# A change to a kernel

A Trainium2 kernel in Tile. Each change is traced through the code before it is run; then its result is given, and at the end why.

## The inputs

From the reference program:

~~~python
kernel_name = 'mk_xattn_ffn_d4_seqx_r8_f1ecb8'
~~~

The reference program's inputs, by name, type and shape:

~~~text
x: float32 [16, 64, 512]
ctx_4096: float32 [16, 64, 512]
L0_xattn_Wq: float32 [64, 64]
L0_xattn_bq: float32 [64]
L0_xattn_Wk: float32 [64, 64]
L0_xattn_bk: float32 [64]
L0_xattn_Wv: float32 [64, 64]
L0_xattn_bv: float32 [64]
L0_xattn_Wo: float32 [64, 64]
L0_xattn_bo: float32 [64]
L0_ffn_w_gate: float32 [256, 512]
L0_ffn_s_wgate: float32 [256]
L0_ffn_w_up: float32 [256, 512]
L0_ffn_s_wup: float32 [256]
L0_ffn_w_down: float32 [512, 256]
L0_ffn_s_wdown: float32 [512]
L0_ffn_inv_gate: float32 [512]
L0_ffn_inv_up: float32 [512]
L0_ffn_inv_inter: float32 [256]
L1_xattn_Wq: float32 [512, 4096]
L1_xattn_Wk: float32 [512, 1024]
L1_xattn_Wv: float32 [512, 1024]
L1_xattn_Wo: float32 [4096, 512]
L1_xattn_q_norm_w: float32 [128]
L1_xattn_k_norm_w: float32 [128]
L1_ffn_weight: float32 [512, 512]
L1_ffn_bias: float32 [512]
L2_xattn_Wq: float32 [512, 512]
L2_xattn_Wk: float32 [512, 128]
L2_xattn_Wv: float32 [512, 128]
L2_xattn_Wo: float32 [512, 512]
L2_ffn_A: float32 [64, 16, 512]
L2_ffn_B: float32 [64, 512, 16]
L2_ffn_Wr: float32 [64, 512]
L3_xattn_Wq: float32 [1536, 512]
L3_xattn_Wk: float32 [384, 512]
L3_xattn_Wv: float32 [384, 512]
L3_xattn_Wo: float32 [512, 1536]
L3_ffn_weight_q3: int32 [8192, 32]
L3_ffn_weight_ranges: float16 [8192, 2]
L3_ffn_bias: float16 [512]
~~~

## The kernel

This version passes the check below.

~~~python
from contextlib import ExitStack
import concourse.bass as bass
import concourse.tile as tile
from concourse import mybir
from concourse._compat import with_exitstack
from concourse.masks import make_identity
F32 = mybir.dt.float32
F16 = mybir.dt.float16
BF16 = mybir.dt.bfloat16
I32 = mybir.dt.int32
U32 = mybir.dt.uint32
AF = mybir.ActivationFunctionType
ALU = mybir.AluOpType
AX = mybir.AxisListType
P = 128
B, S, D = 16, 64, 512
NTOK = B * S
NT = NTOK // P
NC = D // P
LN_EPS = 1e-5
MAGIC = 12582912.0
LOWEST = -3.4e38
W_LEN = 5376
def bc(ap, axis, n):
    a = ap.unsqueeze(axis)
    shape = list(a.shape)
    shape[axis] = n
    return a.to_broadcast(shape)
def windows(ap, first, n_win, length):
    return bass.AP(
        tensor=ap.tensor,
        offset=ap.offset + first,
        ap=[list(ap.ap[0]), [1, n_win], [1, length]],
    )
PAGE = 2048
class Block:
    def __init__(self, ctx, tc):
        self.tc, self.nc = tc, tc.nc
        nc = self.nc
        self.ctx = ctx
        self.const = ctx.enter_context(tc.tile_pool(name="const", bufs=1))
        self.psum = ctx.enter_context(
            tc.tile_pool(name="psum", bufs=8, space=bass.MemoryType.PSUM)
        )
        self.ident = self.const.tile([P, P], F32, tag="ident", name="ident")
        make_identity(nc, self.ident)
        self.ident16 = self.const.tile([P, P], BF16, tag="ident16", name="ident16")
        nc.vector.tensor_copy(self.ident16, self.ident)
        self.mhalf = self.const.tile([P, 32], F32, tag="mhalf", name="mhalf")
        nc.gpsimd.memset(self.mhalf, -0.5)
        self.mmagic = self.const.tile([P, 1], F32, tag="mmagic", name="mmagic")
        nc.gpsimd.memset(self.mmagic, -MAGIC)
        self.x = [
            self.const.tile([P, D], F32, tag=f"x{t}", name=f"x{t}") for t in range(NT)
        ]
        self.kvT = self.const.tile([P, NC, NT, 4, S], F32, tag="kvT", name="kvT")
    def stream(self, c, t):
        return self.kvT[:, c, t, 1:3, :].rearrange("p b s -> p (b s)")
    def both(self, c, b):
        two = slice(2 * (b % 2), 2 * (b % 2) + 2)
        return self.kvT[:, c, b // 2, two, :].rearrange("p b s -> p (b s)")
    def context(self, c, b):
        return self.kvT[:, c, b // 2, 3 * (b % 2), :]
class Lane:
    def __init__(self, k, name, side, banks):
        self.k, self.tc, self.nc, self.name = k, k.tc, k.nc, name
        self.side, self.banks = side, banks
        self.small = self.pool(k.ctx, "small", 4)
    def pool(self, es, name, bufs=2):
        return es.enter_context(
            self.tc.tile_pool(
                name=f"{self.name}_{name}", bufs=bufs, side=self.side, reuse_waits="tile"
            )
        )
    def bank(self, shape, name, dtype=F32):
        return self.k.psum.tile(
            shape, dtype, tag=f"ps_{self.name}", bufs=self.banks, name=name
        )
    def pages(self, es):
        self.wpool = self.pool(es, "w", 4)
    def page(self, name, n):
        return self.wpool.tile([P, PAGE], F32, tag="w", name=name)[:, :n]
    def rsqrt(self, out, v):
        self.nc.gpsimd.tensor_tensor(out, v, self.k.mhalf[:, : v.shape[1]], ALU.pow)
    def layernorm(self, t, out):
        nc, x = self.nc, self.k.x[t]
        st = self.small.tile([P, 6], F32, tag="st", name="st")
        nc.vector.bn_stats(st, x)
        mv = self.small.tile([P, 2], F32, tag="mv", name="mv")
        nc.vector.bn_aggr(mv, st)
        rs = self.small.tile([P, 2], F32, tag="rs", name="rs")
        nc.vector.tensor_scalar_add(rs[:, 0:1], mv[:, 1:2], LN_EPS)
        self.rsqrt(rs[:, 1:2], rs[:, 0:1])
        nc.vector.tensor_scalar(out, x, mv[:, 0:1], rs[:, 1:2], ALU.subtract, ALU.mult)
    def transposed(self, src, n, name, dtype=F32):
        ps = self.bank([P, n, P], name, dtype)
        ident = self.k.ident if dtype == F32 else self.k.ident16
        for c in range(n):
            self.nc.tensor.transpose(ps[:, c, :], src[:, c * P : (c + 1) * P], ident)
        return ps
    def add_to(self, t, ps):
        self.nc.vector.tensor_tensor(self.k.x[t], self.k.x[t], ps, ALU.add)
class Normed:
    def __init__(self, ln, pool, tiles):
        self.ln, self.pool, self.tiles = ln, pool, tiles
        self.n_norm = self.n_tr = 0
        self.xn = {}
    def norm(self, t):
        xn = self.pool.tile([P, D], F32, tag="xn", name="xn", bufs=2)
        self.ln.layernorm(t, xn)
        self.xn[t] = xn
    def turn(self, t):
        ps = self.ln.transposed(self.xn.pop(t), NC, "ps_xT")
        self.ln.nc.scalar.copy(
            self.ln.k.kvT[:, :, t, 1:3, :].rearrange("p c b s -> p c (b s)"), ps
        )
    def need(self, i):
        n = len(self.tiles)
        while self.n_norm < min(i + 3, n) or self.n_tr < min(i + 2, n):
            if self.n_norm < n and self.n_norm < self.n_tr + 2:
                self.norm(self.tiles[self.n_norm])
                self.n_norm += 1
            else:
                self.turn(self.tiles[self.n_tr])
                self.n_tr += 1
class Need:
    def __init__(self, n, rate):
        self.n, self.rate = n, rate
def ticks(units, steps, gate=lambda unit: None):
    for n in range(len(units) + max(lag for lag, _, _ in steps)):
        if n < len(units):
            need = gate(units[n])
            if need is not None:
                yield need
        for lag, step, cost in steps:
            if 0 <= n - lag < len(units):
                step(units[n - lag])
                yield cost
class WindowAttention:
    WIN, LEFT, NH = 16, 8, 32
    NG = 4
    def __init__(self, es, ln, ctx_in, wt, bias):
        self.ln, self.ctx_in = ln, ctx_in
        k, nc = ln.k, ln.nc
        NH = self.NH
        pool = ln.pool(es, "l0c", 1)
        self.group = pool.tile([P, 2, NH], F32, tag="group", name="group")
        nc.gpsimd.memset(self.group, 0.0)
        self.spread = pool.tile([P, 2 * P], F32, tag="spread", name="spread")
        for i in range(2):
            nc.vector.tensor_reduce(
                self.group[:, i, 16 * i : 16 * (i + 1)],
                k.ident.rearrange("p (h d) -> p h d", d=8),
                AX.X,
                ALU.add,
            )
        for w in range(self.NG):
            rows = slice(w * NH, (w + 1) * NH)
            nc.vector.tensor_copy(
                self.spread[rows].rearrange("p (h d) -> p h d", d=8),
                bc(k.ident[rows, rows], 2, 8),
            )
        self.wbd = pool.tile([P, 4, P], F32, tag="wbd", name="wbd")
        nc.gpsimd.memset(self.wbd, 0.0)
        self.bcol = pool.tile([P, 4], F32, tag="bcol", name="bcol")
        for r in range(2):
            rows = slice(r * S, (r + 1) * S)
            nc.sync.dma_start(self.wbd[rows, :, rows], wt)
            nc.sync.dma_start(self.bcol[rows, :], bias)
    def run(self, tiles, n_sums):
        with ExitStack() as es:
            self.pool = self.ln.pool(es, "l0a", 1)
            yield from self.weights(tiles)
            for i, t in enumerate(tiles):
                yield from self.output(i, t, n_sums)
    def inputs(self, t):
        ln, nc, pool, LEFT = self.ln, self.ln.nc, self.pool, self.LEFT
        cn = pool.tile([P, D], F32, tag="cn", name="cn")
        nc.sync.dma_start(cn, self.ctx_in[t * P : (t + 1) * P, :])
        xn = pool.tile([P, D], F32, tag="xn", name="xn")
        ln.layernorm(t, xn)
        qs = pool.tile([P, D], F32, tag="qs", name="qs", bufs=2)
        kp = pool.tile([P, D + self.WIN], F32, tag="kp", name="kp", bufs=2)
        vp = pool.tile([P, D + self.WIN], F32, tag="vp", name="vp", bufs=2)
        for pad in (kp, vp):
            nc.gpsimd.memset(pad[:, :LEFT], 0.0)
            nc.gpsimd.memset(pad[:, LEFT + D :], 0.0)
        for j, (src, dst) in enumerate(
            ((xn, qs), (cn, kp[:, LEFT : LEFT + D]), (cn, vp[:, LEFT : LEFT + D]))
        ):
            ps = ln.bank([P, D], "ps_qkv")
            nc.tensor.matmul(ps, lhsT=self.wbd[:, j, :], rhs=src, start=True, stop=True)
            nc.scalar.activation(dst, ps, AF.Identity, bias=self.bcol[:, j : j + 1])
        return qs, kp, vp
    def products(self, name):
        return self.pool.tile([P, self.NG, D], F32, tag="prod", name=name, bufs=2)
    def weights(self, tiles):
        ln, nc, pool = self.ln, self.ln.nc, self.pool
        WIN, NH, NG = self.WIN, self.NH, self.NG
        self.kept = []
        for t in tiles:
            self.kept.append(self.inputs(t))
            yield 3.0
        dots = pool.tile([P, WIN // NG, D], F32, tag="dots", name="dots")
        for g in range(WIN // NG):
            ps = ln.bank([P, D], "ps_dot")
            for i, (qs, kp, _) in enumerate(self.kept):
                prod = self.products("prod")
                nc.vector.tensor_tensor(
                    prod, bc(qs, 1, NG), windows(kp, g * NG, NG, D), ALU.mult
                )
                for w in range(NG):
                    nc.tensor.matmul(
                        ps[w * NH : (w + 1) * NH],
                        lhsT=self.group[:, i, :],
                        rhs=prod[:, w, :],
                        start=i == 0,
                        stop=i == 1,
                    )
                yield 2.6
            nc.scalar.copy(dots[:, g, :], ps)
        self.att = pool.tile([P, WIN // NG, D], F32, tag="att", name="att")
        es_of = {}
        for c in range(NC + 1):
            if c < NC:
                ps = ln.bank([P, WIN, NH], "ps_dotT")
                for g in range(WIN // NG):
                    nc.tensor.transpose(
                        ps[:, g * NG : (g + 1) * NG, :].rearrange("p w h -> p (w h)"),
                        dots[:, g, c * P : (c + 1) * P],
                        ln.k.ident,
                    )
                e = pool.tile([P, WIN, NH], F32, tag="e", name="e", bufs=2)
                mx = ln.small.tile([P, NH], F32, tag="mx0", name="mx0")
                nc.vector.tensor_reduce(mx, ps.rearrange("p w h -> p h w"), AX.X, ALU.max)
                nc.vector.tensor_tensor(e, ps, bc(mx, 1, WIN), ALU.subtract)
                nc.scalar.activation(e, e, AF.Exp, scale=8.0**-0.5)
                sm = ln.small.tile([P, NH], F32, tag="sm0", name="sm0")
                nc.vector.tensor_reduce(sm, e.rearrange("p w h -> p h w"), AX.X, ALU.add)
                nc.vector.reciprocal(sm, sm)
                nc.gpsimd.tensor_tensor(e, e, bc(sm, 1, WIN), ALU.mult)
                es_of[c] = e
                yield 2.3
            if c > 0:
                ps = ln.transposed(
                    es_of[c - 1].rearrange("p w h -> p (w h)"), WIN // NG, "ps_att"
                )
                nc.scalar.copy(self.att[:, :, (c - 1) * P : c * P], ps)
                yield 0.5
    def output(self, i, t, n_sums):
        ln, nc = self.ln, self.ln.nc
        NH, NG = self.NH, self.NG
        n_groups = self.WIN // NG
        vp = self.kept[i][2]
        po = None
        sums = []
        def project(last):
            nonlocal po
            first = po is None
            if first:
                po = ln.bank([P, D], "ps_o")
            nc.tensor.matmul(
                po, lhsT=self.wbd[:, 3, :], rhs=sums.pop(0), start=first, stop=last
            )
        acc = None
        for g in range(n_groups):
            pv = self.products("pv")
            pss = []
            for w in range(NG):
                rows = slice(w * NH, (w + 1) * NH)
                ps = ln.bank([P, D], "ps_exp")
                nc.tensor.matmul(
                    ps,
                    lhsT=self.spread[rows, i * P : (i + 1) * P],
                    rhs=self.att[rows, g, :],
                    start=True,
                    stop=True,
                )
                pss.append(ps)
            for w, ps in enumerate(pss):
                o = g * NG + w
                nc.vector.tensor_tensor(pv[:, w, :], ps, vp[:, o : o + D], ALU.mult)
            nc.gpsimd.tensor_tensor(pv[:, 0:2, :], pv[:, 0:2, :], pv[:, 2:4, :], ALU.add)
            if g % (n_groups // n_sums) == 0:
                acc = self.pool.tile([P, D], F32, tag="acc", name="acc", bufs=2)
                nc.gpsimd.tensor_tensor(acc, pv[:, 0, :], pv[:, 1, :], ALU.add)
            else:
                nc.gpsimd.tensor_tensor(acc, acc, pv[:, 0, :], ALU.add)
                nc.gpsimd.tensor_tensor(acc, acc, pv[:, 1, :], ALU.add)
            yield 3.0
            if sums:
                project(False)
            if (g + 1) % (n_groups // n_sums) == 0:
                sums.append(acc)
        yield 2.0
        project(True)
        x = ln.k.x[t]
        nc.vector.scalar_tensor_tensor(x, po, self.bcol[:, 3:4], x, ALU.add, ALU.add)
class Int8Ffn:
    IN, H = 512, 256
    QMAX, LIMIT = 127.0, 10.0
    def __init__(self, es, ln, w_gu, w_down, rows):
        self.ln, nc = ln, ln.nc
        pool = ln.pool(es, "l0w", 1)
        w = pool.tile([P, 3072], F32, tag="w", name="w_l0f")
        self.wgu = w[:, 0:2048].rearrange("p (c j n) -> p c j n", c=NC, j=2)
        self.wd = w[:, 2048:3072].rearrange("p (c n) -> p c n", c=2)
        nc.sync.dma_start(w[:, 0:2048], w_gu)
        nc.sync.dma_start(w[:, 2048:3072], w_down)
        rv = pool.tile([P, sum(r.shape[0] for r in rows)], F32, tag="rv", name="rv")
        at = 0
        self.vec = []
        for r in rows:
            n = r.shape[0]
            nc.sync.dma_start(rv[:, at : at + n], r.partition_broadcast(P))
            self.vec.append(rv[:, at : at + n])
            at += n
    def run(self, tiles):
        with ExitStack() as es:
            yield from self.steps(tiles, self.ln.pool(es, "l0f"))
    def steps(self, tiles, pool):
        ln, k, nc = self.ln, self.ln.k, self.ln.nc
        IN, H, QMAX, LIMIT = self.IN, self.H, self.QMAX, self.LIMIT
        wgu, wd = self.wgu, self.wd
        inv_gate, inv_up, s_wgate, s_wup, inv_inter, s_wdown = self.vec
        normed = Normed(ln, pool, tiles)
        kept = {}
        def scaled(src, inv, n, tag, engine):
            xs = pool.tile([P, n], F32, tag=f"xs{tag}", name="xs")
            engine.tensor_tensor(xs, src, inv, ALU.mult)
            sc = ln.small.tile([P, 2], F32, tag=f"sc{tag}", name="sc", bufs=6)
            nc.vector.tensor_reduce(sc[:, 0:1], xs, AX.X, ALU.max, apply_absolute_value=True)
            nc.vector.tensor_scalar(
                sc[:, 0:1], sc[:, 0:1], 1.0 / QMAX, 1e-8, ALU.mult, ALU.max
            )
            nc.vector.reciprocal(sc[:, 1:2], sc[:, 0:1])
            nc.vector.tensor_scalar(xs, xs, sc[:, 1:2], MAGIC, ALU.mult, ALU.add)
            return xs, sc[:, 0:1]
        def integers(xs, n, tag):
            ps = ln.transposed(xs, n // P, "ps_q")
            qT = pool.tile([P, n // P, P], F32, tag=f"qT{tag}", name="qT")
            nc.scalar.activation(qT, ps, AF.Identity, bias=k.mmagic)
            nc.gpsimd.tensor_scalar(qT, qT, QMAX, -QMAX, ALU.min, ALU.max)
            return qT
        def norm(t):
            xb = pool.tile([P, IN], BF16, tag="xb", name="xb")
            ln.layernorm(t, xb)
            kept[t] = [
                scaled(xb, inv, IN, str(j), nc.gpsimd) for j, inv in enumerate((inv_gate, inv_up))
            ]
        def turn(t):
            kept[t] = [(integers(xs, IN, str(j)), sc) for j, (xs, sc) in enumerate(kept[t])]
        def hidden(t):
            out = []
            for j, sw in enumerate((s_wgate, s_wup)):
                qT, sc = kept[t][j]
                ps = ln.bank([P, H], "ps_gu")
                for c in range(NC):
                    nc.tensor.matmul(
                        ps,
                        lhsT=qT[:, c, :],
                        rhs=wgu[:, c, j, :],
                        start=c == 0,
                        stop=c == NC - 1,
                    )
                o = pool.tile([P, H], F32, tag=f"o{j}", name="o")
                nc.vector.scalar_tensor_tensor(o, ps, sc, sw, ALU.mult, ALU.mult)
                out.append(o)
            gate, up = out
            sg = pool.tile([P, H], F32, tag="sg", name="sg")
            nc.scalar.activation(sg, gate, AF.Exp, scale=-1.0)
            nc.vector.tensor_scalar_add(sg, sg, 1.0)
            nc.vector.reciprocal(sg, sg)
            nc.vector.tensor_tensor(gate, gate, sg, ALU.mult)
            nc.vector.tensor_tensor(gate, gate, up, ALU.mult)
            inter = pool.tile([P, H], BF16, tag="inter", name="inter")
            nc.vector.tensor_scalar(inter, gate, LIMIT, -LIMIT, ALU.min, ALU.max)
            kept[t] = scaled(inter, inv_inter, H, "i", nc.vector)
        def turn_hidden(t):
            xs, sc = kept[t]
            kept[t] = integers(xs, H, "i"), sc
        def down(t):
            qT, sc = kept.pop(t)
            ps = ln.bank([P, D], "ps_dn")
            for c in range(2):
                nc.tensor.matmul(
                    ps, lhsT=qT[:, c, :], rhs=wd[:, c, :], start=c == 0, stop=c == 1
                )
            y = pool.tile([P, D], F32, tag="y", name="y")
            nc.vector.scalar_tensor_tensor(y, ps, sc, s_wdown, ALU.mult, ALU.mult)
            nc.gpsimd.tensor_tensor(k.x[t], k.x[t], y, ALU.add)
        yield from ticks(
            tiles,
            [
                (0, norm, 5.0),
                (2, hidden, 4.0),
                (1, turn, 1.0),
                (6, normed.turn, 0.5),
                (4, down, 1.0),
                (3, turn_hidden, 0.5),
                (5, normed.norm, 1.5),
            ],
        )
class Attention:
    G = 4
    def __init__(self, ln, pool, hd):
        self.ln, self.nc, self.pool, self.hd = ln, ln.nc, pool, hd
        self.scale = hd**-0.5
    def weights(self, qT, kT):
        nc, ln = self.nc, self.ln
        ps = ln.bank([P, 4, P], "ps_s")
        for i in range(4):
            nc.tensor.matmul(
                ps[:, i, :],
                lhsT=qT[:, i // 2, 2 * (i % 2) : 2 * (i % 2) + 2, :].rearrange(
                    "p g s -> p (g s)"
                ),
                rhs=kT[:, i // 2, :],
                start=True,
                stop=True,
            )
        mx = ln.small.tile([P, 4], F32, tag="mx", name="mx")
        nc.vector.tensor_reduce(mx, ps, AX.X, ALU.max)
        nc.vector.tensor_scalar_mul(mx, mx, -self.scale)
        p = self.pool.tile([P, 4, P], F32, tag="p", name="p", bufs=2)
        sm = ln.small.tile([P, 4], F32, tag="sm", name="sm")
        for i in range(4):
            nc.scalar.activation(
                p[:, i, :],
                ps[:, i, :],
                AF.Exp,
                bias=mx[:, i : i + 1],
                scale=self.scale,
                accum_out=sm[:, i : i + 1],
            )
        nc.vector.reciprocal(sm, sm)
        nc.gpsimd.tensor_tensor(p, p, bc(sm, 2, P), ALU.mult)
        return p
    def turned(self, p):
        ps = self.ln.transposed(p.rearrange("p i n -> p (i n)"), 4, "ps_pT")
        pT = self.pool.tile([P, 2, 2 * P], F32, tag="pT", name="pT")
        self.nc.vector.tensor_copy(
            pT.rearrange("p b n -> p (b n)"), ps.rearrange("p i n -> p (i n)")
        )
        return pT
    def values(self, pT, v):
        ps = self.ln.bank([self.hd, 2, self.G, S], "ps_a")
        for j in range(2):
            self.nc.tensor.matmul(
                ps[:, j, :, :], lhsT=v[:, j, :], rhs=pT[:, j, :], start=True, stop=True
            )
        return ps
    def project(self, t, chunks, wo):
        ps = self.ln.bank([P, D], "ps_wo")
        for g, a in enumerate(chunks):
            self.nc.tensor.matmul(
                ps, lhsT=a, rhs=wo[:, g, :], start=g == 0, stop=g == len(chunks) - 1
            )
        self.ln.add_to(t, ps)
def normed_attention(ln, groups, rates, w_in, norms):
    k, nc = ln.k, ln.nc
    HD, NKV = 128, 8
    with ExitStack() as es:
        wpool = ln.pool(es, "l1w")
        pool = ln.pool(es, "l1a")
        at = Attention(ln, pool, HD)
        G = at.G
        nw = pool.tile([P, 2], F32, tag="nw", name="nw", bufs=1)
        nc.sync.dma_start(nw, norms)
        nqk = pool.tile([P, 1], F32, tag="nqk", name="nqk", bufs=1)
        nc.vector.tensor_tensor(nqk, nw[:, 0:1], nw[:, 1:2], ALU.mult)
        NQ, NKVW = NC * G * HD, NC * 2 * HD
        w_qkv, w_o, kept = {}, {}, {}
        def qkv_weights(n):
            if n < NKV * len(groups) and n not in w_qkv:
                w = wpool.tile([P, NQ + NKVW], F32, tag="qkv", name=f"l1a_w{n}")
                nc.sync.dma_start(w, w_in[n % NKV, :, : NQ + NKVW])
                w_qkv[n] = (
                    w[:, :NQ].rearrange("p (c n) -> p c n", c=NC),
                    w[:, NQ:].rearrange("p (c n) -> p c n", c=NC),
                )
        def out_weights(n):
            if n >= 0 and n not in w_o:
                w = wpool.tile([P, G * D], F32, tag="o", name=f"l1a_o{n}")
                nc.sync.dma_start(w, w_in[n % NKV, :, NQ + NKVW :])
                w_o[n] = w.rearrange("p (g n) -> p g n", g=G)
        qkv_weights(0)
        def keys_values(u):
            n, t = u
            if t == groups[n // NKV][0]:
                qkv_weights(n + 1)
                out_weights(n - 1)
            ps = ln.bank([P, 2, 2, HD], "ps_kv")
            for j in range(2):
                for c in range(NC):
                    nc.tensor.matmul(
                        ps[:, j, :, :],
                        lhsT=k.both(c, 2 * t + j),
                        rhs=w_qkv[n][1][:, c, :],
                        start=c == 0,
                        stop=c == NC - 1,
                    )
            sq = pool.tile([P, 6, HD], F32, tag="sq", name="sq", bufs=1)
            nc.scalar.activation(sq[:, 4:6, :], ps[:, :, 0, :], AF.Square)
            kn = pool.tile([P, 2, HD], F32, tag="kn", name="kn")
            nc.scalar.copy(kn, ps[:, :, 0, :])
            v = pool.tile([P, 2, HD], F32, tag="v", name="v", bufs=4)
            nc.scalar.copy(v, ps[:, :, 1, :])
            kept[u] = dict(v=v, sq=sq, kn=kn)
        def queries(u):
            n, t = u
            d = kept[u]
            ps = ln.bank([P, G, HD], "ps_q")
            for c in range(NC):
                nc.tensor.matmul(
                    ps,
                    lhsT=k.stream(c, t),
                    rhs=w_qkv[n][0][:, c, :],
                    start=c == 0,
                    stop=c == NC - 1,
                )
            sq, kn = d.pop("sq"), d["kn"]
            nc.scalar.activation(sq[:, 0:4, :], ps, AF.Square)
            qn = pool.tile([P, G, HD], F32, tag="qn", name="qn")
            nc.scalar.copy(qn, ps)
            r = ln.small.tile([P, 6], F32, tag="r", name="r")
            nc.vector.tensor_reduce(r, sq, AX.X, ALU.add)
            nc.vector.tensor_scalar(r, r, 1.0 / HD, 1e-6, ALU.mult, ALU.add)
            ln.rsqrt(r, r)
            nc.vector.tensor_tensor(qn, qn, bc(r[:, 0:4], 2, HD), ALU.mult)
            nc.vector.tensor_tensor(kn, kn, bc(r[:, 4:6], 2, HD), ALU.mult)
            d["qn"] = qn
        def turn(u):
            d = kept[u]
            ps = ln.transposed(d.pop("qn").rearrange("p g d -> p (g d)"), G, "ps_qT")
            qT = pool.tile([P, 2, G, S], F32, tag="qT", name="qT")
            nc.scalar.copy(
                qT.rearrange("p b g s -> p g b s"), ps.rearrange("p g (b s) -> p g b s", b=2)
            )
            ps = ln.transposed(d.pop("kn").rearrange("p b d -> p (b d)"), 2, "ps_kT")
            kT = pool.tile([P, 2, P], F32, tag="kT", name="kT")
            nc.scalar.mul(kT, ps, nqk)
            d.update(qT=qT, kT=kT)
        def scores(u):
            d = kept[u]
            d["p"] = at.weights(d.pop("qT"), d.pop("kT"))
        def turn_weights(u):
            d = kept[u]
            d["pT"] = at.turned(d.pop("p"))
        def values(u):
            d = kept[u]
            ps = at.values(d.pop("pT"), d.pop("v"))
            aT = pool.tile([P, G, 2, S], F32, tag="aT", name="aT")
            nc.scalar.copy(aT.rearrange("p g b s -> p b g s"), ps)
            d["aT"] = aT
        def project(u):
            n, t = u
            out_weights(n)
            aT = kept.pop(u)["aT"]
            at.project(t, [aT[:, g].rearrange("p b s -> p (b s)") for g in range(G)], w_o[n])
        needs = {(NKV * i, ts[0]): Need(i, rates[i]) for i, ts in enumerate(groups)}
        yield from ticks(
            [(NKV * i + h, t) for i, ts in enumerate(groups) for h in range(NKV) for t in ts],
            [
                (0, keys_values, 3.4),
                (2, scores, 0.9),
                (0, queries, 3.4),
                (3, turn_weights, 0.4),
                (4, project, 3.4),
                (3, values, 0.9),
                (1, turn, 0.7),
            ],
            lambda u: needs.pop(u, None),
        )
def mxfp4_ffn(ln, tiles, w_in, bias):
    k, nc = ln.k, ln.nc
    BLK = 32
    NB = D // BLK
    w = ln.page("w_l1f", 2048)
    nc.sync.dma_start(w, w_in)
    wn = w.rearrange("p (t n) -> p t n", t=NC)
    with ExitStack() as es:
        pool = ln.pool(es, "l1f")
        bf = pool.tile([P, D], F32, tag="bf", name="bf", bufs=1)
        nc.sync.dma_start(bf, bias.partition_broadcast(P))
        def binade(out, src):
            nc.vector.tensor_single_scalar(
                out.bitcast(U32), src.bitcast(U32), 0x7F800000, ALU.bitwise_and
            )
        def quantised(src):
            am = ln.small.tile([P, NB], F32, tag="am", name="am")
            x3 = src.rearrange("p (n i) -> p n i", i=BLK)
            nc.vector.tensor_reduce(am, x3, AX.X, ALU.max, apply_absolute_value=True)
            top = ln.small.tile([P, NB], F32, tag="top", name="top")
            binade(top, am)
            lim = ln.small.tile([P, 3, NB], F32, tag="lim", name="lim")
            for i, f in enumerate((0.25, 1.5, -1.5)):
                nc.vector.tensor_scalar_mul(lim[:, i, :], top, f)
            m = pool.tile([P, D], F32, tag="m", name="m")
            binade(m, src)
            m3 = m.rearrange("p (n i) -> p n i", i=BLK)
            nc.vector.tensor_tensor(m3, m3, bc(lim[:, 0, :], 2, BLK), ALU.max)
            u = pool.tile([P, D], F32, tag="u", name="u")
            nc.vector.scalar_tensor_tensor(u, m, MAGIC / 2, src, ALU.mult, ALU.add)
            nc.vector.scalar_tensor_tensor(u, m, -MAGIC / 2, u, ALU.mult, ALU.add)
            u3 = u.rearrange("p (n i) -> p n i", i=BLK)
            nc.vector.tensor_tensor(u3, u3, bc(lim[:, 2, :], 2, BLK), ALU.max)
            q = pool.tile([P, D], BF16, tag="q", name="q")
            nc.vector.tensor_tensor(
                q.rearrange("p (n i) -> p n i", i=BLK), u3, bc(lim[:, 1, :], 2, BLK), ALU.min
            )
            return q
        wT = pool.tile([P, NC, D], BF16, tag="wT", name="wT", bufs=1)
        kept = {}
        def quantise(u):
            kind, i = u
            if kind == "w":
                kept[u] = quantised(wn[:, i, :])
            else:
                xn = pool.tile([P, D], F32, tag="xn", name="xn")
                ln.layernorm(i, xn)
                kept[u] = quantised(xn)
                nc.gpsimd.tensor_tensor(k.x[i], k.x[i], bf, ALU.add)
        def turn(u):
            kind, i = u
            ps = ln.transposed(kept.pop(u), NC, "ps_mx", BF16)
            if kind == "w":
                nc.scalar.copy(wT[:, :, i * P : (i + 1) * P], ps)
            else:
                xT = pool.tile([P, NC, P], BF16, tag="xT", name="xT")
                nc.scalar.copy(xT, ps)
                kept[u] = xT
        def product(u):
            kind, i = u
            if kind == "w":
                return
            xT = kept.pop(u)
            ps = ln.bank([P, D], "ps_o")
            for c in range(NC):
                nc.tensor.matmul(
                    ps, lhsT=xT[:, c, :], rhs=wT[:, c, :], start=c == 0, stop=c == NC - 1
                )
            ln.add_to(i, ps)
        units = [("w", i) for i in range(NC)] + [("x", t) for t in tiles]
        yield from ticks(units, [(0, quantise, 8.0), (2, product, 0.9), (1, turn, 0.3)])
def small_head_attention(ln, tiles, w_in):
    k, nc = ln.k, ln.nc
    HD, R, NP = 16, 4, 4
    NTL = len(tiles)
    t0 = tiles[0]
    wkv, wq, wo = ln.page("w_l2k", 1024), ln.page("w_l2q", 2048), ln.page("w_l2o", 2048)
    nc.sync.dma_start(wkv, w_in[:, 2048:3072])
    nc.sync.dma_start(wq, w_in[:, 0:2048])
    nc.sync.dma_start(wo, w_in[:, 3072:5120])
    wk = wkv[:, 0:512].rearrange("p (c n) -> p c n", c=NC)
    wv = wkv[:, 512:1024].rearrange("p (c n) -> p c n", c=NC)
    wq = wq.rearrange("p (c n) -> p c n", c=NC)
    wo = wo.rearrange("p (c n) -> p c n", c=NC)
    with ExitStack() as es:
        pool = ln.pool(es, "l2a")
        odd = pool.tile([P, 2], F32, tag="odd", name="odd", bufs=1)
        nc.vector.tensor_reduce(
            odd, k.ident.rearrange("p (i j d) -> p j i d", j=2, d=HD), AX.XY, ALU.add
        )
        normed = Normed(ln, pool, tiles)
        kbd = pool.tile([P, 2 * NTL, 2, S], F32, tag="kbd", name="kbd", bufs=1)
        for i in range(0, NTL, 4):
            ps = ln.bank([P, 8, S], "ps_k")
            for c in range(NC):
                nc.tensor.matmul(
                    ps,
                    lhsT=wk[:, c, :],
                    rhs=k.kvT[:, c, t0 + i : t0 + i + 4, 0:4:3, :],
                    start=c == 0,
                    stop=c == NC - 1,
                )
            for j in range(2):
                nc.scalar.mul(kbd[:, 2 * i : 2 * i + 8, j, :], ps, odd[:, j : j + 1])
            yield 3.4
        vbd = pool.tile([P, 2 * NTL, NP, 2, HD], F32, tag="vbd", name="vbd", bufs=1)
        nc.gpsimd.memset(vbd, 0.0)
        for i in range(0, NTL, 2):
            ps = ln.bank([P, 4, NP, 2, HD], "ps_v")
            for b in range(4):
                for c in range(NC):
                    for j in range(2):
                        nc.tensor.matmul(
                            ps[j * S : (j + 1) * S, b],
                            lhsT=k.context(c, 2 * (t0 + i) + b),
                            rhs=wv[:, c, :],
                            start=c == 0,
                            stop=c == NC - 1,
                        )
            for j in range(2):
                rows = slice(j * S, (j + 1) * S)
                nc.vector.tensor_copy(
                    vbd[rows, 2 * i : 2 * i + 4, :, j, :], ps[rows, :, :, j, :]
                )
            yield 3.4
        for i in range(NTL):
            normed.need(i)
            yield 0.5
        qT = pool.tile([P, R, 2 * NTL, S], F32, tag="qT", name="qT", bufs=1)
        for i in range(0, NTL, 4):
            for r in range(R):
                ps = ln.bank([P, 8, S], "ps_q")
                for c in range(NC):
                    nc.tensor.matmul(
                        ps,
                        lhsT=wq[:, c, r * P : (r + 1) * P],
                        rhs=k.kvT[:, c, t0 + i : t0 + i + 4, 1:3, :],
                        start=c == 0,
                        stop=c == NC - 1,
                    )
                nc.scalar.copy(qT[:, r, 2 * i : 2 * i + 8, :], ps)
                yield 3.4
        kept = {}
        def scores(n):
            pss = [ln.bank([P, R * 2, S], "ps_s") for _ in range(NP)]
            for r in range(R):
                for i, ps in enumerate(pss):
                    rows = slice(2 * HD * i, 2 * HD * (i + 1))
                    for m in range(2):
                        nc.tensor.matmul(
                            ps[m * S : (m + 1) * S, 2 * r : 2 * r + 2, :],
                            lhsT=qT[rows, r, 2 * n + m, :],
                            rhs=kbd[rows, 2 * n + m],
                            start=True,
                            stop=True,
                        )
            kept[n] = []
            for ps in pss:
                mx = ln.small.tile([P, R * 2], F32, tag="mx2", name="mx2")
                nc.vector.tensor_reduce(mx, ps, AX.X, ALU.max)
                p = pool.tile([P, R * 2, S], F32, tag="p", name="p", bufs=6)
                nc.vector.tensor_tensor(p, ps, bc(mx, 2, S), ALU.subtract)
                nc.scalar.activation(p, p, AF.Exp, scale=HD**-0.5)
                sm = ln.small.tile([P, R * 2], F32, tag="sm2", name="sm2")
                nc.vector.tensor_reduce(sm, p, AX.X, ALU.add)
                nc.vector.reciprocal(sm, sm)
                nc.gpsimd.tensor_tensor(p, p, bc(sm, 2, S), ALU.mult)
                kept[n].append(p)
        def turn(n):
            pT = pool.tile([P, NP, R, P], F32, tag="pT", name="pT", bufs=1)
            for i, p in enumerate(kept[n]):
                ps = ln.transposed(p.rearrange("p h s -> p (h s)"), R, "ps_pT")
                nc.scalar.copy(pT[:, i], ps)
            kept[n] = pT
        def values(n):
            pT = kept[n]
            pa = ln.bank([P, R, P], "ps_a")
            for m in range(2):
                for i in range(NP):
                    nc.tensor.matmul(
                        pa[2 * HD * i : 2 * HD * (i + 1), :, m * S : (m + 1) * S],
                        lhsT=vbd[:, 2 * n + m, i].rearrange("p j d -> p (j d)"),
                        rhs=pT[:, i, :, m * S : (m + 1) * S],
                        start=True,
                        stop=True,
                    )
            aT = pool.tile([P, R, P], F32, tag="aT", name="aT")
            nc.scalar.copy(aT, pa)
            kept[n] = aT
        def project(n):
            aT = kept.pop(n)
            ps = ln.bank([P, D], "ps_wo")
            for r in range(R):
                nc.tensor.matmul(
                    ps, lhsT=aT[:, r, :], rhs=wo[:, r, :], start=r == 0, stop=r == R - 1
                )
            ln.add_to(t0 + n, ps)
        yield from ticks(
            range(NTL),
            [(1, turn, 2.0), (2, project, 3.4), (1, values, 1.0), (0, scores, 3.0)],
        )
def lora_experts(ln, tiles, w_a, w_r, w_b):
    k, nc = ln.k, ln.nc
    KE, R = 64, 16
    KR = KE * R
    SCALING = 2.0
    wa, wb = [], []
    for ws, src in ((wa, w_a), (wb, w_b)):
        for i in range(2):
            ws.append(ln.page("w_l2f", PAGE))
            nc.sync.dma_start(ws[i], src[:, i * PAGE : (i + 1) * PAGE])
    wa = [w[:, c * KR : (c + 1) * KR] for w in wa for c in range(2)]
    wb = [w[:, j * D : (j + 1) * D] for w in wb for j in range(4)]
    with ExitStack() as es:
        pool = ln.pool(es, "l2f")
        wr = pool.tile([P, NC, KE], F32, tag="wr", name="wr", bufs=1)
        nc.sync.dma_start(wr.rearrange("p c n -> p (c n)"), w_r)
        normed = Normed(ln, pool, tiles)
        normed.need(-1)
        kept = {}
        def router(t):
            normed.need(tiles.index(t))
            ps = ln.bank([P, KE], "ps_r")
            for c in range(NC):
                nc.tensor.matmul(
                    ps, lhsT=k.stream(c, t), rhs=wr[:, c, :], start=c == 0, stop=c == NC - 1
                )
            sc = pool.tile([P, KE], F32, tag="sc", name="sc")
            nc.scalar.copy(sc, ps)
            left = sc
            best = []
            for i in range(2):
                m8 = ln.small.tile([P, 8], F32, tag=f"m8{i}", name="m8")
                nc.vector.max(m8, left)
                nxt = pool.tile([P, KE], F32, tag=f"left{i}", name="left")
                nc.vector.match_replace(nxt, m8, left, LOWEST)
                left = nxt
                best.append(m8)
            gate = pool.tile([P, KE], F32, tag="gate", name="gate")
            nc.vector.tensor_tensor(gate, left, sc, ALU.not_equal)
            sm = ln.small.tile([P, 2], F32, tag="smr", name="smr")
            nc.vector.tensor_scalar_mul(sm[:, 0:1], best[0][:, 0:1], -1.0)
            nc.scalar.activation(sc, sc, AF.Exp, bias=sm[:, 0:1])
            nc.vector.tensor_tensor(gate, gate, sc, ALU.mult)
            nc.vector.tensor_reduce(sm[:, 1:2], gate, AX.X, ALU.add)
            nc.vector.reciprocal(sm[:, 1:2], sm[:, 1:2])
            nc.vector.tensor_scalar_mul(gate, gate, sm[:, 1:2])
            kept[t] = gate
        def hidden(t):
            gate = kept[t]
            hg = pool.tile([P, KE, R], F32, tag="hg", name="hg")
            for i in range(2):
                ps = ln.bank([P, KE // 2, R], "ps_h")
                for c in range(NC):
                    nc.tensor.matmul(
                        ps,
                        lhsT=k.stream(c, t),
                        rhs=wa[c][:, i * 512 : (i + 1) * 512],
                        start=c == 0,
                        stop=c == NC - 1,
                    )
                part = slice(i * KE // 2, (i + 1) * KE // 2)
                nc.vector.tensor_tensor(
                    hg[:, part, :], ps, bc(gate[:, part], 2, R), ALU.mult
                )
            kept[t] = hg
        def turn(t):
            flat = kept[t].rearrange("p k r -> p (k r)")
            hT = pool.tile([P, KR // P, P], F32, tag="hT", name="hT")
            for i in range(2):
                ps = ln.transposed(flat[:, i * 512 : (i + 1) * 512], 4, "ps_hT")
                nc.scalar.copy(hT[:, 4 * i : 4 * i + 4, :], ps)
            kept[t] = hT
        def output(t):
            hT = kept.pop(t)
            ps = ln.bank([P, D], "ps_o")
            for j in range(KR // P):
                nc.tensor.matmul(
                    ps, lhsT=hT[:, j, :], rhs=wb[j], start=j == 0, stop=j == KR // P - 1
                )
            nc.vector.scalar_tensor_tensor(k.x[t], ps, SCALING, k.x[t], ALU.mult, ALU.add)
        yield from ticks(
            tiles,
            [(0, router, 0.9), (2, output, 6.9), (0, hidden, 6.9), (1, turn, 0.9)],
        )
def packed_attention(ln, tiles, w_in, w_v):
    k, nc = ln.k, ln.nc
    HD, NKV = 96, 4
    with ExitStack() as es:
        pool = ln.pool(es, "l3a")
        at = Attention(ln, pool, HD)
        G = at.G
        NJ = G * HD // P
        R = P - HD
        wv = ln.page("l3a_wv", NC * NKV * HD)
        nc.sync.dma_start(wv, w_v)
        wv = wv.rearrange("p (c n) -> p c n", c=NC)
        normed = Normed(ln, pool, tiles)
        normed.need(-1)
        nb = 2 * len(tiles)
        v_all = pool.tile([P, nb, NKV * HD], F32, tag="v_all", name="v_all", bufs=1)
        for i, t in enumerate(tiles):
            normed.need(i)
            for j in range(2):
                ps = ln.bank([P, NKV * HD], "ps_v")
                for c in range(NC):
                    nc.tensor.matmul(
                        ps,
                        lhsT=k.both(c, 2 * t + j),
                        rhs=wv[:, c, :],
                        start=c == 0,
                        stop=c == NC - 1,
                    )
                nc.scalar.copy(v_all[:, 2 * i + j, :], ps)
                yield 2.6
        heads, kept = {}, {}
        def head_weights(h):
            if h < NKV and h not in heads:
                n_q, n_k = NC * G * HD, NC * HD
                n = n_q + n_k
                wa, wb = ln.page(f"l3a_w{h}", n), ln.page(f"l3a_o{h}", NJ * D)
                nc.sync.dma_start(wa, w_in[h, :, :n])
                nc.sync.dma_start(wb, w_in[h, :, n:])
                heads[h] = (
                    wa[:, :n_q].rearrange("p (c n) -> p c n", c=NC),
                    wa[:, n_q:n].rearrange("p (c n) -> p c n", c=NC),
                    wb.rearrange("p (g n) -> p g n", g=NJ),
                )
        def keys(u):
            h, t = u
            if t == tiles[0]:
                head_weights(h)
                head_weights(h + 1)
            wk = heads[h][1]
            ps = ln.bank([HD, 4, P], "ps_k")
            for c in range(NC):
                nc.tensor.matmul(
                    ps, lhsT=wk[:, c, :], rhs=k.kvT[:, c, t : t + 2], start=c == 0, stop=c == NC - 1
                )
            kT = pool.tile([HD, 4, P], F32, tag="kT", name="kT")
            nc.scalar.copy(kT, ps)
            kept[u] = dict(kT=kT)
        def queries(u):
            h, t = u
            wq = heads[h][0]
            qT = pool.tile([HD, 4, G, S], F32, tag="qT", name="qT")
            for j0, n in ((0, 2), (2, 1)):
                ps = ln.bank([P, n, 4, S], "ps_q")
                for j in range(n):
                    for c in range(NC):
                        nc.tensor.matmul(
                            ps[:, j],
                            lhsT=wq[:, c, (j0 + j) * P : (j0 + j + 1) * P],
                            rhs=k.kvT[:, c, t : t + 2, 1:3, :],
                            start=c == 0,
                            stop=c == NC - 1,
                        )
                nc.vector.tensor_copy(
                    qT[:, :, j0 : j0 + n, :].rearrange("p b j s -> p j b s"), ps[:HD]
                )
                for j in range(n):
                    r = R * (j0 + j)
                    nc.scalar.copy(qT[r : r + R, :, NJ, :], ps[HD:, j])
            kept[u]["qT"] = qT
        def scores(u):
            d = kept[u]
            qT, kT = d.pop("qT"), d.pop("kT")
            d["p"] = [
                at.weights(qT[:, 2 * i : 2 * i + 2], kT[:, 2 * i : 2 * i + 2]) for i in range(2)
            ]
        def turn_weights(u):
            d = kept[u]
            d["pT"] = [at.turned(p) for p in d.pop("p")]
        def values(u):
            h, t = u
            d = kept[u]
            aP = pool.tile([P, NJ, 4, S], F32, tag="aP", name="aP")
            for i, pT in enumerate(d.pop("pT")):
                b = 2 * (tiles.index(t) + i)
                ps = at.values(pT, v_all[:, b : b + 2, h * HD : (h + 1) * HD])
                two = slice(2 * i, 2 * i + 2)
                nc.scalar.copy(
                    aP[:HD, :, two, :].rearrange("p g b s -> p b g s"), ps[:, :, :NJ, :]
                )
                for j in range(NJ):
                    nc.scalar.copy(aP[HD:, j, two, :], ps[R * j : R * (j + 1), :, NJ, :])
            d["aP"] = aP
        def project(u):
            h, t = u
            aP = kept.pop(u)["aP"]
            for i in range(2):
                chunks = [
                    aP[:, j, 2 * i : 2 * i + 2, :].rearrange("p b s -> p (b s)")
                    for j in range(NJ)
                ]
                at.project(t + i, chunks, heads[h][2])
        yield from ticks(
            [(h, t) for h in range(NKV) for t in tiles[::2]],
            [
                (0, keys, 3.4),
                (1, scores, 1.8),
                (0, queries, 5.2),
                (2, turn_weights, 0.9),
                (3, project, 5.2),
                (2, values, 1.7),
            ],
        )
def q3_ffn(ln, tiles, w_q, w_ranges, bias, out):
    k, nc = ln.k, ln.nc
    GRP = 32
    NGR = D // GRP
    q3 = ln.page("w_l3f", 2048).bitcast(I32)
    nc.sync.dma_start(q3, w_q)
    with ExitStack() as es:
        pool = ln.pool(es, "l3f")
        wf = pool.tile([P, NC * D], F32, tag="wf", name="wf", bufs=1)
        r16 = pool.tile([P, NC * NGR, 2], F16, tag="r16", name="r16", bufs=1)
        nc.sync.dma_start(r16, w_ranges)
        b16 = pool.tile([P, D], F16, tag="b16", name="b16", bufs=1)
        nc.sync.dma_start(b16, bias.partition_broadcast(P))
        bf = pool.tile([P, D], F32, tag="bf", name="bf", bufs=1)
        nc.vector.tensor_copy(bf, b16)
        r = pool.tile([P, 2, NC * NGR], F32, tag="r", name="r", bufs=1)
        nc.vector.tensor_copy(r, r16.rearrange("p n j -> p j n"))
        nc.vector.tensor_tensor(r[:, 1, :], r[:, 1, :], r[:, 0, :], ALU.subtract)
        wT = pool.tile([P, NC, D], F32, tag="wT", name="wT", bufs=1)
        kept = {}
        def values(u):
            kind, i = u
            if kind == "w":
                part = wf[:, i * D : (i + 1) * D]
                nc.vector.tensor_scalar_mul(part, q3[:, i * D : (i + 1) * D], 1.0 / 7.0)
                w3 = part.rearrange("p (n i) -> p n i", i=GRP)
                groups = slice(i * NGR, (i + 1) * NGR)
                nc.vector.tensor_tensor(w3, w3, bc(r[:, 1, groups], 2, GRP), ALU.mult)
                nc.vector.tensor_tensor(w3, w3, bc(r[:, 0, groups], 2, GRP), ALU.add)
                kept[u] = part
            else:
                xn = pool.tile([P, D], F32, tag="xn", name="xn")
                ln.layernorm(i, xn)
                nc.gpsimd.tensor_tensor(k.x[i], k.x[i], bf, ALU.add)
                kept[u] = xn
        def turn(u):
            kind, i = u
            ps = ln.transposed(kept.pop(u), NC, "ps_xT")
            if kind == "w":
                nc.scalar.copy(wT[:, :, i * P : (i + 1) * P], ps)
            else:
                xT = pool.tile([P, NC, P], F32, tag="xT", name="xT")
                nc.scalar.copy(xT, ps)
                kept[u] = xT
        def product(u):
            kind, i = u
            if kind == "w":
                return
            xT = kept.pop(u)
            ps = ln.bank([P, D], "ps_o")
            for c in range(NC):
                nc.tensor.matmul(
                    ps, lhsT=xT[:, c, :], rhs=wT[:, c, :], start=c == 0, stop=c == NC - 1
                )
            ln.add_to(i, ps)
            nc.sync.dma_start(out[i * P : (i + 1) * P, :], k.x[i])
        units = [("w", i) for i in range(NC)] + [("x", t) for t in tiles]
        yield from ticks(units, [(0, values, 2.0), (2, product, 3.4), (1, turn, 0.5)])
def merged(main, side):
    marks = 0
    rate = 1.0
    owed = 0.0
    def advance():
        nonlocal marks
        cost = next(side, None)
        if cost is MARK:
            marks += 1
            return 0.0
        return cost
    for cost in main:
        if isinstance(cost, Need):
            while marks <= cost.n:
                advance()
            owed, rate = 0.0, cost.rate
            continue
        owed += rate * cost
        while owed > 0:
            cost = advance()
            if cost is None:
                owed = 0.0
                break
            owed -= cost
MARK = object()
@with_exitstack
def decoder_kernel(ctx: ExitStack, tc: tile.TileContext, i: dict, out: bass.AP):
    nc = tc.nc
    k = Block(ctx, tc)
    a, b = Lane(k, "a", "left", 4), Lane(k, "b", "right", 4)
    groups = [[2 * n, 2 * n + 1] for n in range(NT // 2)]
    halves = [list(range(NT // 2)), list(range(NT // 2, NT))]
    def first_layers(ln):
        with ExitStack() as es:
            attention = WindowAttention(es, ln, i["ctx"], i["l0a_w"], i["l0a_b"])
            for t in range(NT):
                nc.sync.dma_start(k.x[t], i["x"][t * P : (t + 1) * P, :])
            ffn = Int8Ffn(
                es,
                ln,
                i["l0f_gu"],
                i["l0f_down"],
                [i[f"l0f_{n}"] for n in ("ig", "iu", "sg", "su", "ii", "sd")],
            )
            for c in range(NC):
                for r in range(2):
                    nc.sync.dma_start(k.kvT[:, c, :, 3 * r, :], i["ctxT"][c, :, :, r, :])
            for n, tiles in enumerate(groups):
                yield from attention.run(tiles, 4 if n == 0 else 1)
                yield from ffn.run(tiles)
                yield MARK
    def last_layers(ln, tiles):
        yield from small_head_attention(ln, tiles, i["l2a_w"])
        yield from lora_experts(ln, tiles, i["l2f_a"], i["l2f_r"], i["l2f_b"])
        yield from packed_attention(ln, tiles, i["l3a_w"], i["l3a_v"])
        yield from q3_ffn(ln, tiles, i["l3f_q"], i["l3f_r"], i["l3f_b"], out)
    def side():
        yield from first_layers(b)
        b.pages(ctx)
        yield from mxfp4_ffn(b, halves[0], i["l1f_w"], i["l1f_b"])
        yield MARK
        yield from last_layers(b, halves[0])
    def main():
        yield from normed_attention(a, groups, [0.5, 0.5, 0.5, 0.4], i["l1a_w"], i["l1a_n"])
        yield Need(len(groups), 1.0)
        a.pages(ctx)
        yield from mxfp4_ffn(a, halves[1], i["l1f_w"], i["l1f_b"])
        yield from last_layers(a, halves[1])
    with tc.manual_schedule(engines={mybir.EngineType.PE}):
        other = side()
        merged(main(), other)
        for _ in other:
            pass
def laid_out(a):
    import numpy as np
    def chunks(w):
        return w.reshape(-1, P, w.shape[1]).transpose(1, 0, 2).reshape(P, -1)
    a = {n: np.asarray(v) for n, v in a.items()}
    i = {"x": a["x"].reshape(NTOK, D), "ctx": a["ctx_4096"].reshape(NTOK, D)}
    i["ctxT"] = i["ctx"].T.reshape(NC, P, NT, 2, S)
    i["l0a_w"] = np.stack([a[f"L0_xattn_W{n}"].T for n in "qkvo"], 1)
    i["l0a_b"] = np.stack([a[f"L0_xattn_b{n}"] for n in "qkvo"], 1)
    i["l0f_gu"] = chunks(np.concatenate([a["L0_ffn_w_gate"].T, a["L0_ffn_w_up"].T], 1))
    i["l0f_down"] = chunks(a["L0_ffn_w_down"].T)
    for n, m in zip(
        ("ig", "iu", "ii", "sg", "su", "sd"),
        ("inv_gate", "inv_up", "inv_inter", "s_wgate", "s_wup", "s_wdown"),
    ):
        i[f"l0f_{n}"] = a[f"L0_ffn_{m}"]
    def per_head(wq, wk, wv, wo, hd, n_kv):
        rows = []
        order = np.arange(4 * hd)
        if hd < P:
            order = [
                np.r_[j * hd : (j + 1) * hd, 3 * hd + (P - hd) * j : 3 * hd + (P - hd) * (j + 1)]
                for j in range(3)
            ]
            order = np.concatenate(order)
        for h in range(n_kv):
            q = chunks(wq[:, 4 * h * hd : 4 * (h + 1) * hd][:, order])
            kv = [w[:, h * hd : (h + 1) * hd] for w in (wk, wv) if w is not None]
            o = chunks(wo[4 * h * hd : 4 * (h + 1) * hd][order])
            rows.append(np.concatenate([q, chunks(np.concatenate(kv, 1)), o], 1))
        return np.stack(rows)
    w = [a[f"L1_xattn_W{n}"] for n in "qkvo"]
    i["l1a_w"] = per_head(*w, 128, 8)
    i["l1a_n"] = np.stack([a["L1_xattn_q_norm_w"], a["L1_xattn_k_norm_w"]], 1)
    i["l1f_w"] = chunks(a["L1_ffn_weight"])
    i["l1f_b"] = a["L1_ffn_bias"]
    order = np.arange(D).reshape(8, 4, 16).transpose(1, 0, 2).reshape(-1)
    w = [a[f"L2_xattn_W{n}"] for n in "qkvo"]
    w = [w[0][:, order], w[1], w[2], w[3][order]]
    i["l2a_w"] = np.concatenate([chunks(m) for m in w], 1)
    i["l2f_a"] = chunks(a["L2_ffn_A"].reshape(-1, D).T)
    i["l2f_r"] = chunks(a["L2_ffn_Wr"].T)
    i["l2f_b"] = chunks(a["L2_ffn_B"].transpose(0, 2, 1).reshape(-1, D))
    w = [a[f"L3_xattn_W{n}"].T for n in "qkvo"]
    i["l3a_w"] = per_head(w[0], w[1], None, w[3], 96, 4)
    i["l3a_v"] = chunks(w[2])
    i["l3f_q"] = chunks(a["L3_ffn_weight_q3"].reshape(D, D))
    i["l3f_r"] = chunks(a["L3_ffn_weight_ranges"].reshape(D, -1)).reshape(P, -1, 2)
    i["l3f_b"] = a["L3_ffn_bias"]
    return {n: np.ascontiguousarray(v) for n, v in i.items()}
def kernel(**inputs):
    import concourse.bacc as bacc
    from concourse.bass_utils import run_bass_kernel_spmd
    nc = bacc.Bacc("TRN2", target_bir_lowering=False, num_devices=1)
    arrays, args = {}, {}
    for name, a in laid_out(inputs).items():
        arrays[f"in_{name}"] = a
        args[name] = nc.dram_tensor(
            f"in_{name}", a.shape, mybir.dt.from_np(a.dtype), kind="ExternalInput"
        ).ap()
    out = nc.dram_tensor("out_x", (NTOK, D), F32, kind="ExternalOutput").ap()
    with tile.TileContext(nc) as tc:
        decoder_kernel(tc, args, out)
    r = run_bass_kernel_spmd(nc, [arrays], core_ids=[0])
    return r.results[0]["out_x"].reshape(B, S, D)
~~~

## The check

Each version is built for the chip and then run in the instruction-level simulator with its race detector on. The run must end, and the outputs must be finite and agree with the reference within bounds. A version can fail by a data race, a semaphore race, a deadlock, NaN or inf, wrong values, a read of memory that it has not written, or a refusal by the build. The simulator fills memory that was never written with NaN and refuses most reads of bytes that still belong to an earlier tile. Tile gives a tile its slot at its first write; tiles of one tag take their slots in the order in which the code first writes them, while other ready work may be reordered; a deadlock over slots is found when the kernel is built. The race detector takes semaphore waits and drains, with what follows from them, as order. Queue order serves between TensorE's matmuls and transposes, except in the row-tile case below; on another engine it does not order a compute instruction's write after an earlier compute instruction's read, whatever the distance. It also counts as data races, when nothing orders them, two engines on one PSUM bank and 32-partition quadrant, reads included; two matmuls from different row tiles of one tiling mode into one bank and quadrant; and two Pool instructions in which different Q7 cores both read or both write the same 16 partitions, the cores being counted from each operand's start partition. A wait on an engine's compute instruction covers its earlier compute instructions. Most reads of SBUF or PSUM bytes last written under another tensor's name are refused, padding included.

## Change 1, to the kernel above

~~~diff
--- before.py
+++ after.py
@@ -1105,7 +1105,7 @@
         a.pages(ctx)
         yield from mxfp4_ffn(a, halves[1], i["l1f_w"], i["l1f_b"])
         yield from last_layers(a, halves[1])
-    with tc.manual_schedule(engines={mybir.EngineType.PE}):
+    with tc.manual_schedule(engines={mybir.EngineType.PE, mybir.EngineType.Activation}):
         other = side()
         merged(main(), other)
         for _ in other:
~~~

### Trace

1. The diff has one hunk. `tc.manual_schedule(engines={mybir.EngineType.PE})` gains `mybir.EngineType.Activation`. No buffer, bank, tag, shape or index changes. What changes is the order of ScalarE work: until now only TensorE kept code order, and now every `nc.scalar.*` instruction of both lanes keeps it too. All arithmetic stays the same.

2. Where could a fixed ScalarE order matter? It matters where a ScalarE instruction waits for a slot whose release comes later in code, while that release depends on a ScalarE instruction further behind. Each tag that ScalarE writes first therefore has to be counted in code order.

3. `WindowAttention`: `qs` has bufs=2 and is written for two tiles per run. `dots` and `att` are written once per run. In `output`, `po` plus four `ps_exp` want five banks of four. The fourth `ps_exp` then waits for a `nc.vector.tensor_tensor` read that depends only on an issued matmul. No ScalarE instruction is involved, so this closes.

4. `Int8Ffn`: `qT0`/`qT1` are written by `turn` (lag 1) and read by `hidden` (lag 2), which is listed before `turn`, so one set is live. `qTi` runs from lag 3 to lag 4, with `down` before `turn_hidden`. `sg` is consumed inside `hidden`. All fit two slots.

5. `normed_attention`, middle tick n:
   - `v` has bufs=4. `keys_values(n)` writes while v of n-1, n-2 and n-3 live until `values(n-3)`, which makes exactly four.
   - `kn` has two live (n, and n-1 until `turn`), against bufs 2.
   - `p` has bufs=2. `scores(n-2)` writes one while p of n-3 waits for `turn_weights(n-3)`, which makes two.
   - `sq` has bufs=1, and `queries(n)` finishes it before `keys_values(n+1)`.
   
   All fit.

6. `mxfp4_ffn` reads `xT` in `product` before `turn` writes the next. In `small_head_attention`, `pT` (bufs=1) is written in `turn` and read by `values` of the same tick. `p` there has bufs=6 with four live. In `lora_experts`, `output` reads `hT` before `turn` writes. All fit.

7. `packed_attention` makes two `p` tiles per unit: `at.weights(...) for i in range(2)`. The tile is `self.pool.tile([P, 4, P], F32, tag="p", name="p", bufs=2)`, and its first write is `nc.scalar.activation(p[:, i, :], ...)`. The order in a tick is keys(n), scores(n-1), queries(n), turn_weights(n-2), project(n-3), values(n-2).
   - Tick 0: keys(0), queries(0).
   - Tick 1: keys(1), then scores(0) fills both `p` slots, then queries(1).
   - Tick 2: keys(2), then scores(1) needs a `p` slot. Both still hold unit 0, whose last reads are the transposes in turn_weights(0), later in the same tick.
   
   In code order this wants more than two slots, so the first Exp of scores(1) must wait for turn_weights(0).

8. Can TensorE reach those transposes while that Exp waits? Lane a has four banks (`Lane(k, "a", "left", 4)`), and `ps_k` of keys(2) is freed by its ScalarE copy, which precedes the Exp. Next comes scores(1). Its first `ps_s` is bank one, unread by the Exp. Its second `ps_s` is bank two, whose Exps stand behind the first. queries(2) then takes two `ps_q` banks, for `((0, 2), (2, 1))`, making four.

9. What frees `ps_q`? The DVE `tensor_copy` of `ps[:HD]` can run, but `nc.scalar.copy(qT[r : r + R, :, NJ, :], ps[HD:, j])` is also a reader. Under free ScalarE order that copy can go ahead of the blocked Exp, so a bank comes back. Under code order it stands behind the Exp.

10. The next TensorE work is `turned` for unit 0, whose `self.bank(...)` wants a fifth bank. The cycle is: the Exp of scores(1) waits for a `p` slot; the slot waits for the unit 0 transposes; the transposes wait for a bank; both `ps_s` wait for the Exps and both `ps_q` for copies queued behind them. DVE work cannot break it, since every one of the four banks has a pending ScalarE reader. Lane b has the same four banks and the same code.

11. Could a race or wrong value come first? The order alone alters no operand, and Tile derives its waits from accesses, so none is seen. The cycle is over slots in the schedule and depends on no timing, so the build should find it before simulation. The forecast is a slot deadlock in `packed_attention`, tick 2, between tag `p` and the lane's PSUM tag.

Verdict before the run: it deadlocks (chance of passing: 4 in 100).

### Result

The version deadlocked.

~~~text
DeadlockException: Deadlock detected!
Tile w_l2f_9678 (needed by I-9679, InstDMACopy from kernel.py::785) is waiting for a slot of tag 'w' of pool 'a_w' (bufs=4); all of that tag's slots are held by w_l2f_9672, w_l2f_9674, w_l2f_9676, w_l2o_8709.
Tile l3a_o2_9252 (needed by I-9254, InstDMACopy from kernel.py::897) is waiting for a slot of tag 'w' of pool 'b_w' (bufs=4); all of that tag's slots are held by l3a_o0_8941, l3a_o1_8945, l3a_w1_8944, l3a_w2_9251.
Tile p_9353 (needed by I-9355, InstActivation from kernel.py::428) is waiting for a slot of tag 'p' (without tag= or offset=, a tile's tag is its name) of pool 'b_l3a' (bufs=2); all of that tag's slots are held by p_9104, p_9120.
Tile ps_wo_9422 (needed by I-9423, InstMatmult from kernel.py::768) is waiting for a slot of tag 'ps_a' of pool 'psum' (bufs=4); all of that tag's slots are held by ps_pT_9398, ps_pT_9404, ps_pT_9410, ps_pT_9416.
If the tiles on a line above must be live at the same time, raise bufs= for their tag or give some of them another tag.
  line 1174, in kernel: with tile.TileContext(nc) as tc:
~~~

## Trying a fix

Step 7 found it: `p_9353` of `b_l3a` waits while `p_9104` and `p_9120` hold both slots. Behind its Exp stand lane a's copies of four `ps_pT`, so `ps_wo_9422` blocks TensorE before `turn_weights`. That step must precede `scores` in the tick, which needs no extra slot.

~~~diff
--- before.py
+++ after.py
@@ -973,7 +973,7 @@
             [
                 (0, keys, 3.4),
+                (2, turn_weights, 0.9),
                 (1, scores, 1.8),
                 (0, queries, 5.2),
-                (2, turn_weights, 0.9),
                 (3, project, 5.2),
                 (2, values, 1.7),
~~~

With `turn_weights` first, the older unit's two `p` tiles have their last reads before `scores` writes two more, so two slots suffice in code order. `pT` still has two live tiles until `values`. No pool grows and no operand changes. The other tags counted fit their slots, apart from `ps_exp`, which free VectorE work releases. The moved costs shift the interleaving of the lanes slightly, leaving a small risk over space or a miscounted tag. Chance of passing: 88 in 100.

The patched version passed the check.

The run confirms that the reordered ticks fit two `p` slots and that no second fault was hidden; the patched version was not run on a chip. The patch cures the fault and keeps the change whole. It gives up issuing the next unit's score matmuls ahead of the transposes. "That step must precede `scores` in the tick" is too strong: four `p` slots would also fit the tick's order, space permitting.

## Why change 1 failed

With TensorE and ScalarE both in code order, a tile that ScalarE writes first needs a slot whose earlier readers can all run without any ScalarE work that stands behind that write. Readers ahead of the write in code, or slots enough for all, are two ways to have that. The rule comes from slots given at first write. Before the change, free ScalarE order protected these lines: the copies that empty lane a's banks could pass the waiting Exp.

On a chip. The build stops while the instructions are being ordered, so no program exists and nothing reaches a chip.

The trace in hindsight. The forecast of a slot deadlock in `packed_attention` was right. Step 7 decided it and holds: two `p` per unit, both still held at tick 2.

Step 10 is false in "The next TensorE work is `turned` for unit 0": lane a's `turn` and `project` come first, and TensorE stops in that `project`. Step 11 is false in "between tag `p` and the lane's PSUM tag": the `p` slots are lane b's, and the full banks in the report are lane a's.

The bank count of steps 8 and 9 (two `ps_s`, two `ps_q`) is made for one lane alone. It is not the stall reported, and that single-lane lock was not run. In the patched version the transposes come before `scores`, so neither form of the cycle can start from the `p` slots.

To carry over. When another engine is put under `manual_schedule`, look for a tile that this engine writes first whose slot is freed only by later TensorE work. Then follow the merged order of both lanes, asking whether TensorE can get there without a bank or an operand that waits for this engine's work queued behind that write. Where it cannot, see whether the freeing step can stand before the write in the same tick, or whether the tag can be given more slots.
